# Final layernorm scaling of the MoE tile loop moved from the Pool engine to the Vector engine, one trip late, with its semaphore counts

A Trainium2 kernel in raw Bass, reviewed for correctness before it was run.

## The reference

~~~python
import numpy as np
import jax
import jax.numpy as jnp
def _softmax(x, axis=-1):
    return jax.nn.softmax(x, axis=axis)
def _gelu(x):
    return jax.nn.gelu(x, approximate=True)
def _silu(x):
    return jax.nn.silu(x)
def _sigmoid(x):
    return jax.nn.sigmoid(x)
def _layernorm(x, axis=-1, eps=1e-05):
    m = jnp.mean(x, axis=axis, keepdims=True)
    v = jnp.var(x, axis=axis, keepdims=True)
    return (x - m) / jnp.sqrt(v + eps)
def _scatter_add(tgt, idx, src, axis=0):
    return tgt.at[idx].add(src)
def _segment_sum(src, seg, n):
    return jax.ops.segment_sum(src, seg, n)
kernel_name = 'mk_seq_postln_d1_jaxref_r8_0e5d3e'
def setup_inputs(seed: int=0):
    np.random.seed(seed)
    _w = jnp.asarray
    def _L0_attn_setup():
        import jax, jax.numpy as jnp
        import numpy as np
        D_MODEL = 128
        N_HEADS = 16
        LATENT_HEADS = 8
        LATENT_DIM = 64
        N_LATENTS = 64
        WINDOW = 32
        HEAD_DIM = D_MODEL // N_HEADS
        LAT_HD = LATENT_DIM // LATENT_HEADS
        B, S = (2, 512)
        def _pool_to_latents(x):
            Bx, Sx, C = x.shape
            chunk = max(1, Sx // N_LATENTS)
            return x.reshape(Bx, N_LATENTS, chunk, C).mean(axis=2)
        def _local_window_attn(Q, K, V):
            Bx, H, Sx, D = Q.shape
            W = WINDOW
            nb = Sx // W
            Qb = Q.reshape(Bx, H, nb, W, D)
            Kp = jnp.pad(K, ((0, 0), (0, 0), (W, 0), (0, 0))).reshape(Bx, H, nb + 1, W, D)
            Vp = jnp.pad(V, ((0, 0), (0, 0), (W, 0), (0, 0))).reshape(Bx, H, nb + 1, W, D)
            Kw = jnp.concatenate([Kp[:, :, :-1], Kp[:, :, 1:]], axis=3)
            Vw = jnp.concatenate([Vp[:, :, :-1], Vp[:, :, 1:]], axis=3)
            i = jnp.arange(W)[:, None]
            j = jnp.arange(2 * W)[None, :]
            base = (j > i) & (j <= i + W)
            blk0 = (jnp.arange(nb) > 0)[:, None, None] | (j >= W)[None, :, :]
            mask = base[None, :, :] & blk0
            sc = jnp.einsum('bhnid,bhnjd->bhnij', Qb, Kw) / np.sqrt(D).astype(np.float32)
            sc = jnp.where(mask[None, None], sc, -jnp.inf)
            p = jax.nn.softmax(sc, axis=-1)
            out = jnp.einsum('bhnij,bhnjd->bhnid', p, Vw)
            return out.reshape(Bx, H, Sx, D)
        key = jax.random.key(seed)
        ks = jax.random.split(key, 11)
        std = 0.02
        w = lambda k, shp: jax.random.normal(k, shp, jnp.float32) * std
        return {'x': jax.random.normal(ks[0], (B, S, D_MODEL), jnp.float32), 'wq': w(ks[1], (D_MODEL, D_MODEL)), 'wk': w(ks[2], (D_MODEL, D_MODEL)), 'wv': w(ks[3], (D_MODEL, D_MODEL)), 'wgq': w(ks[4], (D_MODEL, LATENT_DIM)), 'wgk': w(ks[5], (D_MODEL, LATENT_DIM)), 'wgv': w(ks[6], (D_MODEL, LATENT_DIM)), 'r_out_w': w(ks[7], (LATENT_DIM, D_MODEL)), 'gate_local_w': w(ks[8], (N_HEADS, HEAD_DIM)), 'gate_remote_w': w(ks[9], (N_HEADS, HEAD_DIM)), 'w_out': w(ks[10], (D_MODEL, D_MODEL))}
    _L0_attn_in = _L0_attn_setup()
    def _L0_ffn_setup():
        import jax, jax.numpy as jnp
        import numpy as np
        HIDDEN = 128
        NUM_EXPERTS = 8
        TOP_K = 2
        B, S = (2, 256)
        key = jax.random.key(seed)
        k1, k2, k3, k4, k5 = jax.random.split(key, 5)
        d, dff, E = (HIDDEN, 4 * HIDDEN, NUM_EXPERTS)
        x = jax.random.normal(k1, (B, S, d), dtype=jnp.float32)
        W1 = jax.random.normal(k2, (E, d, dff), dtype=jnp.float32) * (1.0 / np.sqrt(d))
        b1 = jax.random.normal(k3, (E, dff), dtype=jnp.float32) * 0.01
        W2 = jax.random.normal(k4, (E, dff, d), dtype=jnp.float32) * (1.0 / np.sqrt(dff))
        b2 = jax.random.normal(k5, (E, d), dtype=jnp.float32) * 0.01
        return {'x': x, 'W1': W1, 'b1': b1, 'W2': W2, 'b2': b2}
    _L0_ffn_in = _L0_ffn_setup()
    _d = {'L0_attn_x': _L0_attn_in['x'], 'L0_attn_wq': _L0_attn_in['wq'], 'L0_attn_wk': _L0_attn_in['wk'], 'L0_attn_wv': _L0_attn_in['wv'], 'L0_attn_wgq': _L0_attn_in['wgq'], 'L0_attn_wgk': _L0_attn_in['wgk'], 'L0_attn_wgv': _L0_attn_in['wgv'], 'L0_attn_r_out_w': _L0_attn_in['r_out_w'], 'L0_attn_gate_local_w': _L0_attn_in['gate_local_w'], 'L0_attn_gate_remote_w': _L0_attn_in['gate_remote_w'], 'L0_attn_w_out': _L0_attn_in['w_out'], 'L0_ffn_W1': _L0_ffn_in['W1'], 'L0_ffn_b1': _L0_ffn_in['b1'], 'L0_ffn_W2': _L0_ffn_in['W2'], 'L0_ffn_b2': _L0_ffn_in['b2']}
    _x0 = _d['L0_attn_x']
    _d['L0_attn_x'] = jax.random.normal(jax.random.fold_in(jax.random.key(seed), 1), (4, 512, 128), dtype=_x0.dtype)
    del _x0
    return _d
def reference(L0_attn_x, L0_attn_wq, L0_attn_wk, L0_attn_wv, L0_attn_wgq, L0_attn_wgk, L0_attn_wgv, L0_attn_r_out_w, L0_attn_gate_local_w, L0_attn_gate_remote_w, L0_attn_w_out, L0_ffn_W1, L0_ffn_b1, L0_ffn_W2, L0_ffn_b2):
    def _L0_attn_ref(x, wq, wk, wv, wgq, wgk, wgv, r_out_w, gate_local_w, gate_remote_w, w_out):
        import jax, jax.numpy as jnp
        import numpy as np
        D_MODEL = 128
        N_HEADS = 16
        LATENT_HEADS = 8
        LATENT_DIM = 64
        N_LATENTS = 64
        WINDOW = 32
        HEAD_DIM = D_MODEL // N_HEADS
        LAT_HD = LATENT_DIM // LATENT_HEADS
        B, S = (2, 512)
        def _pool_to_latents(x):
            Bx, Sx, C = x.shape
            chunk = max(1, Sx // N_LATENTS)
            return x.reshape(Bx, N_LATENTS, chunk, C).mean(axis=2)
        def _local_window_attn(Q, K, V):
            Bx, H, Sx, D = Q.shape
            W = WINDOW
            nb = Sx // W
            Qb = Q.reshape(Bx, H, nb, W, D)
            Kp = jnp.pad(K, ((0, 0), (0, 0), (W, 0), (0, 0))).reshape(Bx, H, nb + 1, W, D)
            Vp = jnp.pad(V, ((0, 0), (0, 0), (W, 0), (0, 0))).reshape(Bx, H, nb + 1, W, D)
            Kw = jnp.concatenate([Kp[:, :, :-1], Kp[:, :, 1:]], axis=3)
            Vw = jnp.concatenate([Vp[:, :, :-1], Vp[:, :, 1:]], axis=3)
            i = jnp.arange(W)[:, None]
            j = jnp.arange(2 * W)[None, :]
            base = (j > i) & (j <= i + W)
            blk0 = (jnp.arange(nb) > 0)[:, None, None] | (j >= W)[None, :, :]
            mask = base[None, :, :] & blk0
            sc = jnp.einsum('bhnid,bhnjd->bhnij', Qb, Kw) / np.sqrt(D).astype(np.float32)
            sc = jnp.where(mask[None, None], sc, -jnp.inf)
            p = jax.nn.softmax(sc, axis=-1)
            out = jnp.einsum('bhnij,bhnjd->bhnid', p, Vw)
            return out.reshape(Bx, H, Sx, D)
        Bx, Sx, _ = x.shape
        chunk = max(1, Sx // N_LATENTS)
        Q = (x @ wq).reshape(Bx, Sx, N_HEADS, HEAD_DIM).transpose(0, 2, 1, 3)
        K = (x @ wk).reshape(Bx, Sx, N_HEADS, HEAD_DIM).transpose(0, 2, 1, 3)
        V = (x @ wv).reshape(Bx, Sx, N_HEADS, HEAD_DIM).transpose(0, 2, 1, 3)
        local = _local_window_attn(Q, K, V)
        GQ = (x @ wgq).reshape(Bx, Sx, LATENT_HEADS, LAT_HD).transpose(0, 2, 1, 3)
        GK = _pool_to_latents(x @ wgk).reshape(Bx, N_LATENTS, LATENT_HEADS, LAT_HD).transpose(0, 2, 1, 3)
        GV = _pool_to_latents(x @ wgv).reshape(Bx, N_LATENTS, LATENT_HEADS, LAT_HD).transpose(0, 2, 1, 3)
        lsc = jnp.einsum('bhsd,bhnd->bhsn', GQ, GK) / np.sqrt(LAT_HD).astype(np.float32)
        lmask = jnp.arange(N_LATENTS)[None, :] <= (jnp.arange(Sx) // chunk)[:, None]
        lsc = jnp.where(lmask[None, None], lsc, -jnp.inf)
        lp = jax.nn.softmax(lsc, axis=-1)
        rem = jnp.einsum('bhsn,bhnd->bhsd', lp, GV)
        rem = rem.transpose(0, 2, 1, 3).reshape(Bx, Sx, LATENT_DIM) @ r_out_w
        rem = rem.reshape(Bx, Sx, N_HEADS, HEAD_DIM).transpose(0, 2, 1, 3)
        gl = jax.nn.sigmoid(jnp.einsum('bhsd,hd->bhs', Q, gate_local_w))[..., None]
        gr = jax.nn.sigmoid(jnp.einsum('bhsd,hd->bhs', Q, gate_remote_w))[..., None]
        out = gl * local + gr * rem
        out = out.transpose(0, 2, 1, 3).reshape(Bx, Sx, D_MODEL)
        return out @ w_out
    def _L0_ffn_ref(x, W1, b1, W2, b2):
        import jax, jax.numpy as jnp
        import numpy as np
        HIDDEN = 128
        NUM_EXPERTS = 8
        TOP_K = 2
        B, S = (2, 256)
        Bm, Sm, d = x.shape
        E = W1.shape[0]
        x_flat = x.reshape(-1, d)
        h = jnp.mod(x_flat[:, :TOP_K].sum(axis=1).astype(jnp.int32), E)
        sel = jnp.stack([h, jnp.mod(h + 1, E)], axis=1)
        def step(acc, params):
            e, W1e, b1e, W2e, b2e = params
            w = jnp.any(sel == e, axis=1).astype(x.dtype) / TOP_K
            y = jnp.maximum(x_flat @ W1e + b1e, 0.0) @ W2e + b2e
            return (acc + w[:, None] * y, None)
        init = jnp.zeros_like(x_flat)
        out_flat, _ = jax.lax.scan(step, init, (jnp.arange(E), W1, b1, W2, b2))
        return out_flat.reshape(Bm, Sm, d)
    x = L0_attn_x
    x = _layernorm(x + _L0_attn_ref(x, L0_attn_wq, L0_attn_wk, L0_attn_wv, L0_attn_wgq, L0_attn_wgk, L0_attn_wgv, L0_attn_r_out_w, L0_attn_gate_local_w, L0_attn_gate_remote_w, L0_attn_w_out), axis=-1)
    x = _layernorm(x + _L0_ffn_ref(x, L0_ffn_W1, L0_ffn_b1, L0_ffn_W2, L0_ffn_b2), axis=-1)
    return x
_drawn_inputs = setup_inputs
def setup_inputs(seed=0):
    import zlib
    import numpy as np
    out = dict(_drawn_inputs(seed))
    spreads = {}
    factors = {'L0_attn_wq': 8.0,
     'L0_attn_wk': 7.371,
     'L0_attn_wv': 3.114,
     'L0_attn_wgq': 8.0,
     'L0_attn_wgk': 8.0,
     'L0_attn_wgv': 7.367,
     'L0_attn_r_out_w': 7.57,
     'L0_attn_gate_local_w': 8.0,
     'L0_attn_gate_remote_w': 8.0,
     'L0_attn_w_out': 2.752,
     'L0_ffn_b1': 8.0,
     'L0_ffn_b2': 8.0}
    for name, (base, spread) in spreads.items():
        noise = np.random.default_rng([zlib.crc32(name.encode()), seed]).standard_normal(out[name].shape)
        drawn = base * np.exp(spread * noise) if base else spread * noise
        out[name] = jnp.asarray(drawn.astype(out[name].dtype))
    for name, factor in factors.items():
        out[name] = (out[name] * factor).astype(out[name].dtype)
    return out
~~~

## The kernel before

This version passed the check below.

Parts that the change does not touch are left out, as marked.

~~~python
from contextlib import ExitStack
import concourse.bass as bass
from concourse import mybir
ALU = mybir.AluOpType
ACT = mybir.ActivationFunctionType
AX = mybir.AxisListType
F32 = mybir.dt.float32
BF16 = mybir.dt.bfloat16
I32 = mybir.dt.int32
U32 = mybir.dt.uint32
P = 128
NEG = -1.0e30
ROUND = 12582912.0
def bass_windowed_latent_attention_hash_moe(
    nc, x, wq, wk, wv, wgq, wgk, wgv, r_out_w, gate_l, gate_r, w_out, W1, b1, W2, b2, out, seg,
):
    NB, S, D = x.shape
    H, HD = gate_l.shape
    LD = wgq.shape[1]
    LH = LD // HD
    W = 32
    NL = 64
    CH = S // NL
    E, _, F = W1.shape
    FC = F // P
    KT_ = S // P
    T = NB * KT_
    BLK = P // W
    HP = H // 2
    LP = LH // 2
    PW = 2 * HD + 2
    SCALE = float(HD) ** -0.5
    EPS = 1e-5
    SEG = seg.shape[0] // E
    BA = FC // 2
    RING = 4
    XW = D + 1
    with ExitStack() as ctx:
        def sb(name, shape, dt=F32):
            return ctx.enter_context(nc.sbuf_tensor(name, shape, dt))
        def bank(name, dt=F32):
            return ctx.enter_context(nc.psum_tensor(name, [P, 512], dt))
        def sem(name):
            return ctx.enter_context(nc.semaphore(name))
# ... lines 45 to 62 left out
        KT = sb("KT", [P, 2, S])
        QT = sb("QT", [P, 2, S])
# ... lines 65 to 67 left out
        GQT = sb("GQT", [P, 2, S])
# ... lines 69 to 104 left out
        pos = sb("pos", [P, T], U32)
        padrows = sb("padrows", [P, XW])
        Z = E
        tiles = sb("tiles", [1, 4, Z + E + 1])
# ... lines 109 to 116 left out
        xs = sb("xs", [P, XW])
        xk = sb("xk", [P, RING * XW])
        xsT = sb("xsT", [P, P])
        ha = sb("ha", [P, FC, P])
        hb = sb("hb", [P, FC, P])
        ysum = sb("ysum", [P, D])
        y2 = sb("y2", [P, D])
        st2 = sb("st2", [P, 6])
        mv2 = sb("mv2", [P, 2])
        rstd2 = sb("rstd2", [P, 1])
        yo = sb("yo", [P, D])
        idx = sb("idx", [P, 1], U32)
        bS = [bank(f"bS{j}") for j in range(3)]
# ... lines 130 to 194 left out
        bn2 = sem("bn2")
        yo_ok = sem("yo_ok")
        out_in = sem("out_in")
        rs1 = sem("rs1")
        rs2 = sem("rs2")
        idx_ok = sem("idx_ok")
        chunks = [range(b * KT_, (b + 1) * KT_) for b in range(NB - 1)] + [range(T - KT_, T - 2), range(T - 2, T)]
        def others(t):
# ... lines 203 to 224 left out
        def expand(eng, dst, src, mask, n):
            return eng.tensor_tensor(
                dst, src.unsqueeze(1).to_broadcast([src.shape[0], n, src.shape[1]]),
                mask.unsqueeze(2).to_broadcast([src.shape[0], n, src.shape[1]]), ALU.mult)
        def ahead(eng, *sems, by=1):
            for s in sems:
                eng.sem_inc(s, by)
        @block.sync
        def _(sp):
# ... lines 234 to 248 left out
            sp.dma_start(seg.rearrange("(e s) w -> s e w", e=E)[0:P, :, :],
                         padrows[:].unsqueeze(1).to_broadcast([P, E, XW])).then_inc(padded, 16)
            for b in range(NB):
                sp.wait_ge(x_in[b], 16)
# ... lines 253 to 256 left out
            tail = load_table(sp, tail_table, [0], tails_ok, E * SEG - P)
            first = [0] + load_table(sp, tile_table, [1], table_ok, T + E)
            sp.wait_ge(scattered, 16 * T)
            def load(row, k):
                sp.dma_start(xs[:], seg[bass.ds(row, P), :]).then_inc(tile_in, 16)
                sp.dma_start(xk[:, bass.ds((k % RING) * XW, XW)], seg[bass.ds(row, P), :]).then_inc(kept, 16)
            for e in range(E):
                if e > 0:
                    tail += load_table(sp, tail_table, [e], tails_ok, E * SEG - P)
                    first += load_table(sp, tile_table, [e + 1], table_ok, T + E)
                with sp.Fori(first[e], first[e + 1]) as k:
                    sp.wait_ge(xT_up, k + 1)
                    sp.wait_ge(idx_ok, k + 1)
                    i = nc.s_assert_within(k - first[e], 0, T - 1,
                                           skip_runtime_bounds_check_because="a group has at most all T tiles")
                    load(nc.s_assert_within(tail[e] - i * P, 0, E * SEG - P,
                                            skip_runtime_bounds_check_because="rows of no token precede a group's"), k)
            sp.wait_ge(xT_up, first[E] + 1)
            sp.dma_start(xs[:], seg[(E - 1) * SEG:(E - 1) * SEG + P, :]).then_inc(tile_in, 16)
        @block.gpsimd
        def _(pool):
            count = [0]
            def link(ins):
                count[0] += 1
                ins.then_inc(pool_step, 1)
                pool.wait_ge(pool_step, count[0])
            def keep(v, base, pattern, mult, fill=0.0):
                link(nc.gpsimd.affine_select(out=v, in_=v, compare_op=ALU.is_ge, fill=fill, base=base,
                                             pattern=pattern, channel_multiplier=mult))
            link(nc.gpsimd.memset(ident[:], 0.0))
            nc.gpsimd.affine_select(out=ident[:], in_=ident[:], compare_op=ALU.not_equal, fill=1.0, base=0,
# ... lines 288 to 303 left out
            v = sel_l[0:W, :].rearrange("r (n q) -> r n q", q=W)
            link(nc.gpsimd.affine_select(out=v, in_=v, compare_op=ALU.not_equal, fill=1.0, base=0,
                                         pattern=[[0, BLK], [-1, W]], channel_multiplier=1))
            v = sel_l[W:2 * W, 0:W]
            link(nc.gpsimd.affine_select(out=v, in_=v, compare_op=ALU.not_equal, fill=1.0, base=0,
                                         pattern=[[-1, W]], channel_multiplier=1))
            keep(neg_l[0:W, :, :], -1, [[0, 2], [1, 2 * W]], -1, NEG)
            nc.gpsimd.affine_select(out=neg_l[0:W, :, :], in_=neg_l[0:W, :, :], compare_op=ALU.is_ge, fill=NEG, base=W,
                                    pattern=[[0, 2], [-1, 2 * W]], channel_multiplier=1).then_inc(masks_ok, 1)
            def latent_masks():
                nc.gpsimd.memset(neg_r[:], 0.0)
                link(nc.gpsimd.memset(sel_r[:], 0.0))
                link(nc.gpsimd.memset(sel_r[0:P // CH, :], 1.0))
                keep(sel_r[0:P // CH, :], 0, [[1, P]], -CH)
                keep(sel_r[0:P // CH, :], CH - 1, [[-1, P]], CH)
                nc.gpsimd.affine_select(
                    out=neg_r[0:P // CH, :, :], in_=neg_r[0:P // CH, :, :], compare_op=ALU.is_ge, fill=NEG, base=0,
                    pattern=[[P // CH, KT_], [-1, NL]], channel_multiplier=1).then_inc(masks_ok, 1)
            def routing_constants():
                nc.gpsimd.memset(ones[:], 1.0)
                link(nc.gpsimd.memset(before[:], 1.0))
                keep(before[:], -1, [[1, P]], -1)
                link(nc.gpsimd.memset(padrows[:], 0.0))
                nc.gpsimd.iota(padrows[:, D:XW].bitcast(I32), pattern=[[0, 1]], base=T * P,
                               channel_multiplier=0).then_inc(pad_ok, 1)
                link(nc.gpsimd.iota(eint[:, 0:E], pattern=[[SEG, E]], base=P, channel_multiplier=0))
                link(nc.gpsimd.iota(eint[:, E:], pattern=[[1, E]], base=-3 * E, channel_multiplier=0))
                link(nc.gpsimd.tensor_copy(efl[:], eint[:]))
                link(nc.gpsimd.tensor_copy(nextrow[:], efl[:, 0:E]))
                link(nc.gpsimd.iota(x1[:, :, D].bitcast(I32), pattern=[[P, T]], base=0, channel_multiplier=1))
            def gate_columns():
                pool.wait_ge(g_in, 32)
                for q in range(2):
                    nc.gpsimd.tensor_scalar(gmat[:, q * H:(q + 1) * H], blk16[:], gcol[:, q:q + 1], None,
                                            ALU.mult).then_inc(gmat_ok, 1)
            def expand_k(b):
                pool.wait_ge(pj_free, pj[("K", b)] + 1)
                expand(nc.gpsimd, Kx[:, b % 2, :, W:], KT[:, b % 2, :], slot4[:], 4).then_inc(kx_done, 1)
            def expand_q(b):
                pool.wait_ge(pj_free, pj[("Q", b)] + 1)
                expand(nc.gpsimd, Qg[:, b % 2, :, :], QT[:, b % 2, :], group4[:], 4).then_inc(qg_done, 1)
            def expand_gk(b):
                pool.wait_ge(pj_free, pj[("G", b)] + 1)
                expand(nc.gpsimd, GKx[:, b % 2, :, :], GKs[:, b % 2, :], blk16[:, 0:LH], LH).then_inc(gk_done, 1)
            def layernorm(t):
                q = t % 2
                pool.wait_ge(stats, t + 1)
                link(nc.gpsimd.tensor_scalar(rstd[:, q, :], mv[:, q, 1:2], EPS, None, ALU.add))
                ins = nc.gpsimd.tensor_tensor(rstd[:, q, :], rstd[:, q, :], half[:, 0:1], ALU.pow)
                if t == T - 1:
                    ins.then_inc(rstd_ok, 1)
                    return
                link(ins)
                nc.gpsimd.tensor_scalar(x1[:, t, 0:D], y[:, q, :], mv[:, q, 0:1], rstd[:, q, :],
                                        ALU.subtract, ALU.mult).then_inc(ln_done, 1)
            def scatter(c):
                pool.wait_ge(placed, c + 1)
                if c == 0:
                    pool.wait_ge(padded, 16)
                for t in chunks[c]:
                    pool.wait_ge(ln_done, t + 1)
                    nc.gpsimd.indirect_dma_start(seg, bass.IndirectOffsetOnAxis(ap=pos[:, t:t + 1], axis=0),
                                                 x1[:, t, :], None).then_inc(scattered, 16)
            pool.wait_ge(pj_free, pj[("Q", 0)] + 1)
            expand(nc.gpsimd, Qg[:, 0, :, 0:P], QT[:, 0, 0:P], group4[:], 4).then_inc(qg_done, 1)
            latent_masks()
            gate_columns()
            expand_gk(0)
            expand(nc.gpsimd, Qg[:, 0, :, P:], QT[:, 0, P:], group4[:], 4).then_inc(qg_done, 1)
            routing_constants()
            for t in range(T + 3):
                b, k = divmod(t, KT_)
                if t >= 3:
                    layernorm(t - 3)
                if b + 1 < NB and k < 3:
                    (expand_k, expand_q, expand_gk)[k](b + 1)
                if t == 1:
                    pool.wait_ge(b2_in, 16)
                    nc.gpsimd.tensor_tensor(b2s[:, 0:E - 1, :], b2r[:, 0:E - 1, :], b2r[:, 1:E, :],
                                            ALU.add).then_inc(b2_ok, 1)
                    nc.gpsimd.tensor_tensor(b2s[:, E - 1, :], b2r[:, E - 1, :], b2r[:, 0, :], ALU.add).then_inc(b2_ok, 1)
                if k == 0 and 2 <= b <= NB:
                    scatter(b - 2)
            scatter(NB - 1)
            scatter(NB)
            ahead(pool, idx_ok, yo_ok, rs1, rs2, by=RING)
            first = [0] + load_table(pool, tile_table, range(1, E + 1), table_ok, T + E)
            def store(rows):
                nc.gpsimd.indirect_dma_start(
                    out.rearrange("b s d -> (b s) d"), bass.IndirectOffsetOnAxis(ap=idx[:], axis=0), rows, None,
                    bounds_check=T * P - 1, oob_is_err=False).then_inc(out_in, 16)
            link(nc.gpsimd.tensor_copy(idx[:], padrows[:, D:XW].bitcast(U32)))
            store(padrows[:, 0:D])
            for e in range(E):
                with pool.Fori(first[e], first[e + 1]) as k:
                    pool.wait_ge(bn2, k + 1)
                    nc.gpsimd.tensor_tensor(rstd2[:], mv2[:, 1:2], half[:, 1:2], ALU.add).then_inc(rs1, 1)
                    pool.wait_ge(rs1, k + 1 + RING)
                    nc.gpsimd.tensor_tensor(rstd2[:], rstd2[:], half[:, 0:1], ALU.pow).then_inc(rs2, 1)
                    pool.wait_ge(rs2, k + 1 + RING)
                    pool.wait_ge(out_in, k * 16 + 16)
                    nc.gpsimd.tensor_copy(idx[:], xk[:, bass.ds((k % RING) * XW + D, 1)].bitcast(U32)).then_inc(idx_ok, 1)
                    nc.gpsimd.tensor_scalar(yo[:], y2[:], mv2[:, 0:1], rstd2[:, 0:1],
                                            ALU.subtract, ALU.mult).then_inc(yo_ok, 1)
                    pool.wait_ge(table_ok, 1)
                    pool.wait_ge(idx_ok, k + 1 + RING)
                    pool.wait_ge(yo_ok, k + 1 + RING)
                    store(yo[:])
            pool.wait_ge(table_ok, 1)
            pool.wait_ge(out_in, first[E] * 16 + 16)
        @block.scalar
        def _(act):
            act.dma_start(wk_s[:], wk).then_inc(wk_in, 16)
            act.dma_start(wq_s[:], wq).then_inc(wq_in, 16)
            def take(use):
                kind, n = use
                act.wait_ge(pj_ready, pj[use] + 1)
                q = n % 2
                src = early_bank.get(use, bJ)
                if kind == "xT":
                    i = nc.scalar.copy(xT[:, q, W:], src[:])
                elif kind == "K":
                    i = nc.scalar.copy(KT[:, q, :], src[:])
                elif kind == "Q":
                    i = nc.scalar.copy(QT[:, q, :], src[:])
                elif kind == "GQ":
                    i = nc.scalar.copy(GQT[:, q, :], src[:])
                elif kind == "B":
                    i = nc.scalar.copy(b1c[:], bJ[:, 0:E * FC])
                elif kind == "R":
                    if n >= 1:
                        act.wait_ge(placed, n)
                    m = (len(chunks[n]) + 1) * E
                    i = nc.scalar.copy(ranks[:].rearrange("p k e -> p (k e)")[:, 0:m], bJ[:, 0:m])
                elif kind == "V":
                    if n >= 2:
                        act.wait_ge(pv_done, 3 * (n - 1))
                    for c in range(2):
                        h = slice(64 * c, 64 * c + 64)
                        i = nc.scalar.copy(Vx[h, q, :, :, c * HD:(c + 1) * HD],
                                           bJ[h, 0:BLK * D // 2].rearrange("p (n a d) -> p n a d", n=BLK, d=HD))
                else:
                    nc.scalar.mul(GKs[:, q, :], src[:, 0:NL], 1.0 / CH)
                    for c in range(2):
                        h = slice(64 * c, 64 * c + 64)
                        nc.scalar.mul(GVx[h, q, :, c * HD:(c + 1) * HD],
                                      src[h, NL:NL + LD // 2].rearrange("p (a d) -> p a d", d=HD),
                                      1.0 / CH)
                    i = nc.scalar.activation(gex[:, q, :, :],
                                             src[:, P:P + KT_ * 2 * H].rearrange("p (k g) -> p k g", k=KT_),
                                             ACT.Exp, scale=-1.0)
                i.then_inc(pj_free, 1)
            def exp(t, j):
                act.wait_ge(shifted, 3 * t + j + 1)
                v = Pr[:, t % 2, j, :]
                nc.scalar.activation(v, v, ACT.Exp, scale=SCALE).then_inc(exped, 1)
            def turned_copy(t, j):
                u = 3 * t + j
                act.wait_ge(turned, u + 1)
                if t >= 1:
                    act.wait_ge(pv_done, u - 2)
                nc.scalar.copy(PTs[:, j, :, :], bT[u % 2][:].rearrange("p (c q) -> p c q", c=4)).then_inc(turned_out, 1)
            act.wait_ge(ident_ok, 1)
            nc.scalar.activation(warm[:], ident[0:1, 0:1], ACT.Exp)
            act.wait_ge(vconst_ok, 1)
            for use in first_uses:
                take(use)
            for t in range(T + 3):
                for j in range(2):
                    if 1 <= t <= T:
                        turned_copy(t - 1, j)
                if t >= 3:
                    act.wait_ge(attT_up, t - 2)
                    nc.scalar.copy(attT[:], aT).then_inc(attT_out, 1)
                if t < T:
                    take(("V", t))
                    for use in early_uses if t == 0 else []:
                        take(use)
                    exp(t, 0)
                    exp(t, 1)
                if 1 <= t <= T:
                    turned_copy(t - 1, 2)
                if 2 <= t < T + 2:
                    act.wait_ge(remT_up, t - 1)
                    nc.scalar.copy(remT[:], rT).then_inc(remT_out, 1)
                for use in others(t):
                    take(use)
                if t < T:
                    exp(t, 2)
            take(("R", NB))
            ahead(act, relu_a)
            first = [0] + load_table(act, tile_table, range(1, E + 1), table_ok, T + E)
            for e in range(E):
                a = (e + 1) % E
                with act.Fori(first[e], first[e + 1]) as k:
                    act.wait_ge(up_a, k + 1)
                    act.wait_ge(down, k + 1)
# ... lines 501 to 508 left out
        def _(dve):
# ... lines 510 to 534 left out
            def shift(t, j):
# ... lines 536 to 541 left out
                nc.vector.tensor_tensor(Pr[:, t % 2, j, :].rearrange("p (h k) -> p h k", h=8), s,
                                        mx[:, j, :].unsqueeze(2).to_broadcast([P, 8, 2 * W]),
                                        ALU.subtract).then_inc(shifted, 1)
            def normalise(t):
                q, b, k = t % 2, t // KT_, t % KT_
# ... lines 547 to 549 left out
                link(nc.vector.tensor_tensor(grs[:, q, :], rs[:, q, 0:HP, :].rearrange("p a c -> p (a c)"),
                                             gat[:, b % 2, k, 0:H], ALU.mult))
                nc.vector.tensor_tensor(
                    loc[:, q, :].rearrange("p (a c d) -> p a c d", c=2, d=HD),
                    pv[:, 0:HP, 0:2 * HD].rearrange("p a (c d) -> p a c d", c=2),
                    grs[:, q, :].rearrange("p (a c) -> p a c", c=2).unsqueeze(3).to_broadcast([P, HP, 2, HD]), ALU.mult)
                nc.vector.tensor_tensor(
                    rem[:, q, 0:LD].rearrange("p (a c d) -> p a c d", c=2, d=HD),
                    pv[:, HP:, 0:2 * HD].rearrange("p a (c d) -> p a c d", c=2),
                    rs[:, q, HP:, :].unsqueeze(3).to_broadcast([P, LP, 2, HD]), ALU.mult).then_inc(normed, 1)
            def gate(t):
                q, b, k = t % 2, t // KT_, t % KT_
# ... lines 562 to 564 left out
                link(nc.vector.tensor_tensor(
                    att0[:].rearrange("p (h d) -> p h d", d=HD), rM.rearrange("p (h d) -> p h d", d=HD),
                    gat[:, b % 2, k, H:].unsqueeze(2).to_broadcast([P, H, HD]), ALU.mult))
                nc.vector.tensor_tensor(att[:], att0[:], loc[:, q, :], ALU.add).then_inc(gated, 1)
            def residual(t):
# ... lines 570 to 578 left out
            def mark_rounded(c):
# ... lines 580 to 583 left out
                link(nc.vector.tensor_scalar(near[:, 0:m], tsum[:, 0:m], ROUND, -ROUND, ALU.add, ALU.add))
                link(nc.vector.tensor_tensor(off[:, 0:m], near[:, 0:m], tsum[:, 0:m], ALU.subtract))
            def mark_truncated(c):
                m = len(chunks[c])
                nc.vector.tensor_scalar(over[:, 0:m], off[:, 0:m], 0.0, None, ALU.is_gt)
                link(nc.vector.tensor_scalar(frac[:, 0:m], off[:, 0:m], 0.0, None, ALU.not_equal))
                link(nc.vector.tensor_tensor(near[:, 0:m], near[:, 0:m], over[:, 0:m], ALU.subtract))
                link(nc.vector.scalar_tensor_tensor(frac[:, 0:m], tsum[:, 0:m], 0.0, frac[:, 0:m], ALU.is_lt, ALU.mult))
                link(nc.vector.tensor_tensor(near[:, 0:m], near[:, 0:m], frac[:, 0:m], ALU.add))
            def mark_group(c):
                m = len(chunks[c])
                link(nc.vector.tensor_scalar(off[:, 0:m], near[:, 0:m], 1.0 / E, 3.0 - 0.5 + 0.5 / E, ALU.mult, ALU.add))
                link(nc.vector.tensor_scalar(off[:, 0:m], off[:, 0:m], ROUND, -ROUND, ALU.add, ALU.add))
                link(nc.vector.scalar_tensor_tensor(near[:, 0:m], off[:, 0:m], -float(E), near[:, 0:m],
                                                    ALU.mult, ALU.add))
                nc.vector.tensor_tensor(onehot[:, 0:m, :], near[:, 0:m].unsqueeze(2).to_broadcast([P, m, E]),
                                        efl[:, E:].unsqueeze(1).to_broadcast([P, m, E]),
                                        ALU.is_equal).then_inc(marked, 1)
            def mark(c):
                mark_rounded(c)
                mark_truncated(c)
                mark_group(c)
            def place(c):
                m = len(chunks[c])
                dve.wait_ge(marked, c + 1)
                dve.wait_ge(pj_free, pj[("R", c)] + 1)
                link(nc.vector.tensor_tensor(cand[:, 0:m, :], ranks[:, 0:m, :],
                                             nextrow[:].unsqueeze(1).to_broadcast([P, m, E]), ALU.add))
                link(nc.vector.tensor_tensor(cand[:, 0:m, :], cand[:, 0:m, :], onehot[:, 0:m, :], ALU.mult))
                link(nc.vector.tensor_reduce(posf[:, 0:m], cand[:, 0:m, :], AX.X, ALU.add))
                link(nc.vector.tensor_tensor(nextrow[:], nextrow[:], ranks[:, m, :], ALU.add))
                nc.vector.tensor_copy(pos[:, chunks[c].start:chunks[c].stop], posf[:, 0:m]).then_inc(placed, 1)
            def count_tiles():
                link(nc.vector.tensor_scalar(tiles[:, 3, 0:E], nextrow[0:1, :], -float(P), None, ALU.add))
                nc.vector.tensor_copy(tail_table[:], tiles[:, 3, 0:E]).then_inc(tails_ok, 1)
                n, m = tiles[:, 0, :], tiles[:, 1, :]
                link(nc.vector.tensor_tensor(m[:, Z + 1:], nextrow[0:1, :], efl[0:1, 0:E], ALU.subtract))
                link(nc.vector.tensor_scalar(m[:, Z + 1:], m[:, Z + 1:], 1.0 / P, 0.5 - 0.5 / P, ALU.mult, ALU.add))
                link(nc.vector.tensor_scalar(m[:, Z + 1:], m[:, Z + 1:], ROUND, -ROUND, ALU.add, ALU.add))
                link(nc.vector.tensor_scalar(n[:, Z + 1:], m[:, Z + 1:], 1.0, None, ALU.max))
                src, dst, d = n, m, 1
                while d <= E:
                    link(nc.vector.tensor_tensor(dst[:, Z:], src[:, Z:], src[:, Z - d:Z + E + 1 - d], ALU.add))
                    src, dst, d = dst, (tiles[:, 2, :] if dst is m else m), 2 * d
                nc.vector.tensor_copy(tile_table[:], src[:, Z:]).then_inc(table_ok, 1)
            pooled(0)
            dve.wait_ge(pj_free, pj[("K", 0)] + 1)
            dve.wait_ge(heads_ok, 1)
            for o in (slice(0, P), slice(P, S)):
                expand(nc.vector, Kx[:, 0, :, W + o.start:W + o.stop], KT[:, 0, o], slot4[:], 4).then_inc(kx_done, 1)
            for t in range(T + 3):
                b, k = divmod(t, KT_)
                if 2 <= t < T + 2:
                    normalise(t - 2)
                if t < T:
                    shift(t, 0)
                    if k == 1 and b + 1 < NB:
                        pooled(b + 1)
                    if k == 3 and 1 <= b < NB:
                        mark_rounded(b - 1)
                    shift(t, 1)
                    if k == 3 and 1 <= b < NB:
                        mark_truncated(b - 1)
                    if t == 0:
                        gates(0)
                    if k == 3 and b + 1 < NB:
                        gates(b + 1)
                if k == 0 and 2 <= b <= NB:
                    mark_group(b - 2)
                if t >= 3:
                    residual(t - 3)
                if t < T:
                    shift(t, 2)
                if 2 <= t < T + 2:
                    gate(t - 2)
                if t == T + 1:
                    mark(NB - 1)
                if k == 0 and 2 <= b <= NB:
                    place(b - 2)
            place(NB - 1)
            dve.wait_ge(rstd_ok, 1)
            q = (T - 1) % 2
            nc.vector.tensor_scalar(x1[:, T - 1, 0:D], y[:, q, :], mv[:, q, 0:1], rstd[:, q, :],
                                    ALU.subtract, ALU.mult).then_inc(ln_done, 1)
            mark(NB)
            place(NB)
            count_tiles()
            dve.wait_ge(b2_ok, 2)
            ahead(dve, xT_out, relu_b, biased, y_ok)
            first = [0] + load_table(dve, tile_table, range(1, E + 1), table_ok, T + E)
            def column_copy(k):
                dve.wait_ge(xT_up, k + 2)
                dve.wait_ge(up_b, k + 1)
                nc.vector.tensor_copy(xsT[:], bX[:, 0:P]).then_inc(xT_out, 1)
            column_copy(0)
            for e in range(E):
                a = (e + 1) % E
                with dve.Fori(first[e], first[e + 1]) as k:
                    dve.wait_ge(up_b, k + 2)
                    dve.wait_ge(down, k + 1)
                    for c in range(BA, FC):
                        nc.vector.tensor_scalar(hb[:, c, :], bC[:, c * P:(c + 1) * P], b1c[:, a * FC + c:a * FC + c + 1],
                                                0.0, ALU.add, ALU.max).then_inc(relu_b, 1)
                    column_copy(k + 1)
                    dve.wait_ge(down, k + 2)
                    nc.vector.tensor_tensor(ysum[:], bY[:, 0:D], b2s[:, e, :], ALU.add).then_inc(biased, 1)
                    dve.wait_ge(biased, k + 2)
                    dve.wait_ge(kept, k * 16 + 16)
                    dve.wait_ge(yo_ok, k + RING)
                    nc.vector.scalar_tensor_tensor(y2[:], ysum[:], 0.5, xk[:, bass.ds((k % RING) * XW, D)],
                                                   ALU.mult, ALU.add).then_inc(y_ok, 1)
                    dve.wait_ge(y_ok, k + 2)
                    nc.vector.bn_stats(st2[:], y2[:]).then_inc(bn1, 1)
                    dve.wait_ge(table_ok, 1)
                    dve.wait_ge(bn1, k + 1)
                    nc.vector.bn_aggr(mv2[:], st2[:]).then_inc(bn2, 1)
        @block.tensor
        def _(pe):
            mm = nc.tensor.matmul
            def half_heads(w, c):
                return w[:].rearrange("p (a c d) -> p a c d", c=2, d=HD)[:, :, c, :]
            def fill(use):
                kind, n = use
                if use in early_bank:
                    pe.wait_ge(pj_free, pj[("xT", 0)] + 1)
                elif use == ("V", 0):
                    pe.wait_ge(pj_free, pj[("xT", 0)] + 1)
                elif pj[use] >= 1:
                    pe.wait_ge(pj_free, pj[use])
                q = n % 2
                dst = early_bank.get(use, bJ)
                if kind == "xT":
                    pe.wait_ge(x_in[n], 16)
                    for i in range(KT_):
                        last = nc.tensor.transpose(bJ[:, i * P:(i + 1) * P], x_tok[:, n * KT_ + i, :], ident[:])
                elif kind == "K":
                    if n == 0:
                        pe.wait_ge(wk_in, 16)
                    last = mm(dst[:], wk_s[:], xT[:, q, W:], start=True, stop=True)
                elif kind == "Q":
                    if n == 0:
                        pe.wait_ge(wq_in, 16)
                    last = mm(dst[:], wq_s[:], xT[:, q, W:], start=True, stop=True)
                elif kind == "GQ":
                    if n == 0:
                        pe.wait_ge(wgq_in, 16)
                    last = mm(dst[:], wgq_s[:], xT[:, q, W:], start=True, stop=True)
                elif kind == "B":
                    pe.wait_ge(b_in, 16)
                    last = nc.tensor.transpose(bJ[:, 0:E * FC], b1r[:], ident[0:E * FC, 0:E * FC])
                elif kind == "R":
                    pe.wait_ge(marked, n + 1)
                    m = len(chunks[n])
                    oh = onehot[:].rearrange("p k e -> p (k e)")
                    mm(bJ[:, 0:m * E], before[:], oh[:, 0:m * E], start=True, stop=False, skip_group_check=True)
                    for i in range(1, m + 1):
                        last = mm(bJ[:, i * E:(m + 1) * E], ones[:], oh[:, 0:(m + 1 - i) * E], start=False,
                                  stop=(i == m), skip_group_check=True)
                elif kind == "G":
                    pe.wait_ge(xp_done, n + 1)
                    if n == 0:
                        pe.wait_ge(wg_in, 32)
                        pe.wait_ge(gmat_ok, 2)
                        pe.wait_ge(pj_free, pj[("Q", 0)] + 1)
                    mm(dst[:, 0:NL], wgk_s[:], xp[:, q, :], start=True, stop=True)
                    for r in range(BLK):
                        mm(dst[r * W:(r + 1) * W, NL:NL + LD // 2], xp[:, q, (r % 2) * W:(r % 2 + 1) * W],
                           half_heads(wgv_s, r // 2), start=True, stop=True)
                    for i in range(KT_):
                        last = mm(dst[:, P + i * 2 * H:P + (i + 1) * 2 * H], QT[:, q, i * P:(i + 1) * P], gmat[:],
                                  start=True, stop=True)
                else:
                    b, k = divmod(n, KT_)
                    for i in range(BLK):
                        o = k * P + i * W
                        for r in range(BLK):
                            w = o + (r % 2) * W
                            last = mm(bJ[r * W:(r + 1) * W, i * D // 2:(i + 1) * D // 2], xT[:, b % 2, w:w + W],
                                      half_heads(wv_s, r // 2), start=True, stop=True)
                last.then_inc(pj_ready, 1)
            def mask(t, j):
                if t == 0 and j != 1:
                    pe.wait_ge(masks_ok, 1 + j // 2)
                if t >= 1:
                    pe.wait_ge(shifted, 3 * t + j - 2)
                k = t % KT_
                if j < 2:
                    sel, neg = sel_l, neg_l[:, 1 if k == 0 else 0, :]
                else:
                    sel, neg = sel_r, neg_r[:, k, :]
                mm(bS[j][:], sel[:], neg.unsqueeze(1).to_broadcast([P, 8, 2 * W]),
                   start=True, stop=False, skip_group_check=True)
            def score_local(t, j):
                b, k = divmod(t, KT_)
                q = b % 2
                if t <= 1 and j == 0:
                    pe.wait_ge(kx_done, t + 1)
                    pe.wait_ge(qg_done, t + 1)
                elif k == 0 and j == 0:
                    pe.wait_ge(kx_done, b + 2)
                    pe.wait_ge(qg_done, b + 2)
                for g in range(2):
# ... lines 786 to 871 left out
            pe.wait_ge(f_in, 32)
            ahead(pe, xT_up, up_b, down)
            first = [0] + load_table(pe, tile_table, range(1, E + 1), table_ok, T + E)
            def columns(k):
                pe.wait_ge(tile_in, (k + 1) * 16)
# ... lines 877 to 879 left out
            for e in range(E):
                a = (e + 1) % E
                with pe.Fori(first[e], first[e + 1]) as k:
                    pe.wait_ge(xT_out, k + 2)
                    pe.wait_ge(relu_a, k * (FC + BA) + 1)
# ... lines 885 to 903 left out
_INS = ["L0_attn_x", "L0_attn_wq", "L0_attn_wk", "L0_attn_wv", "L0_attn_wgq", "L0_attn_wgk", "L0_attn_wgv",
        "L0_attn_r_out_w", "L0_attn_gate_local_w", "L0_attn_gate_remote_w", "L0_attn_w_out",
        "L0_ffn_W1", "L0_ffn_b1", "L0_ffn_W2", "L0_ffn_b2"]
def kernel(**inputs):
# ... lines 908 to 913 left out
    for name in _INS:
        a = _np.ascontiguousarray(inputs[name])
        arrays[f"in_{name}"] = a
        args.append(nc.dram_tensor(f"in_{name}", a.shape, _mybir.dt.from_np(a.dtype), kind="ExternalInput").ap())
    shape = inputs["L0_attn_x"].shape
    args.append(nc.dram_tensor("out0", shape, F32, kind="ExternalOutput").ap())
    n = shape[0] * shape[1]
    experts = inputs["L0_ffn_W1"].shape[0]
    args.append(nc.dram_tensor("groups", (experts * (n + P), P + 1), F32, kind="Internal").ap())
# ... lines 923 to 926 left out
~~~

## The change

The change takes the last step of each tile, `yo = (y2 - mean) * rstd`, off Pool and runs it on the Vector engine as `finish(k)`, which completes the previous trip's tile. The Vector engine then need not wait at once for Pool's reciprocal square root, because that latency falls under the next tile's relu and column copy. A second dummy store, a start value of `RING - 1` for `yo_ok`, and zeroed `y2`, `mv2` and `rstd2` absorb the one-trip shift. A last `finish(first[E])` drains the pipeline.

~~~diff
--- before.py
+++ after.py
@@ -385,33 +385,32 @@
                 if k == 0 and 2 <= b <= NB:
                     scatter(b - 2)
             scatter(NB - 1)
             scatter(NB)
-            ahead(pool, idx_ok, yo_ok, rs1, rs2, by=RING)
+            ahead(pool, idx_ok, rs1, rs2, by=RING)
             first = [0] + load_table(pool, tile_table, range(1, E + 1), table_ok, T + E)
             def store(rows):
                 nc.gpsimd.indirect_dma_start(
                     out.rearrange("b s d -> (b s) d"), bass.IndirectOffsetOnAxis(ap=idx[:], axis=0), rows, None,
                     bounds_check=T * P - 1, oob_is_err=False).then_inc(out_in, 16)
             link(nc.gpsimd.tensor_copy(idx[:], padrows[:, D:XW].bitcast(U32)))
             store(padrows[:, 0:D])
+            pool.wait_ge(out_in, 16)
+            store(padrows[:, 0:D])
             for e in range(E):
                 with pool.Fori(first[e], first[e + 1]) as k:
                     pool.wait_ge(bn2, k + 1)
                     nc.gpsimd.tensor_tensor(rstd2[:], mv2[:, 1:2], half[:, 1:2], ALU.add).then_inc(rs1, 1)
                     pool.wait_ge(rs1, k + 1 + RING)
                     nc.gpsimd.tensor_tensor(rstd2[:], rstd2[:], half[:, 0:1], ALU.pow).then_inc(rs2, 1)
-                    pool.wait_ge(rs2, k + 1 + RING)
-                    pool.wait_ge(out_in, k * 16 + 16)
+                    pool.wait_ge(out_in, k * 16 + 32)
                     nc.gpsimd.tensor_copy(idx[:], xk[:, bass.ds((k % RING) * XW + D, 1)].bitcast(U32)).then_inc(idx_ok, 1)
-                    nc.gpsimd.tensor_scalar(yo[:], y2[:], mv2[:, 0:1], rstd2[:, 0:1],
-                                            ALU.subtract, ALU.mult).then_inc(yo_ok, 1)
                     pool.wait_ge(table_ok, 1)
                     pool.wait_ge(idx_ok, k + 1 + RING)
                     pool.wait_ge(yo_ok, k + 1 + RING)
                     store(yo[:])
             pool.wait_ge(table_ok, 1)
-            pool.wait_ge(out_in, first[E] * 16 + 16)
+            pool.wait_ge(out_in, first[E] * 16 + 32)
         @block.scalar
         def _(act):
             act.dma_start(wk_s[:], wk).then_inc(wk_in, 16)
             act.dma_start(wq_s[:], wq).then_inc(wq_in, 16)
@@ -669,13 +668,21 @@
             place(NB)
             count_tiles()
             dve.wait_ge(b2_ok, 2)
             ahead(dve, xT_out, relu_b, biased, y_ok)
+            ahead(dve, yo_ok, by=RING - 1)
+            for v in (y2[:], mv2[:], rstd2[:]):
+                link(nc.vector.memset(v, 0.0))
             first = [0] + load_table(dve, tile_table, range(1, E + 1), table_ok, T + E)
             def column_copy(k):
                 dve.wait_ge(xT_up, k + 2)
                 dve.wait_ge(up_b, k + 1)
                 nc.vector.tensor_copy(xsT[:], bX[:, 0:P]).then_inc(xT_out, 1)
+            def finish(k):
+                dve.wait_ge(rs2, k + RING)
+                dve.wait_ge(out_in, k * 16 + 16)
+                nc.vector.tensor_scalar(yo[:], y2[:], mv2[:, 0:1], rstd2[:, 0:1],
+                                        ALU.subtract, ALU.mult).then_inc(yo_ok, 1)
             column_copy(0)
             for e in range(E):
                 a = (e + 1) % E
                 with dve.Fori(first[e], first[e + 1]) as k:
@@ -684,20 +691,21 @@
                     for c in range(BA, FC):
                         nc.vector.tensor_scalar(hb[:, c, :], bC[:, c * P:(c + 1) * P], b1c[:, a * FC + c:a * FC + c + 1],
                                                 0.0, ALU.add, ALU.max).then_inc(relu_b, 1)
                     column_copy(k + 1)
+                    finish(k)
                     dve.wait_ge(down, k + 2)
                     nc.vector.tensor_tensor(ysum[:], bY[:, 0:D], b2s[:, e, :], ALU.add).then_inc(biased, 1)
                     dve.wait_ge(biased, k + 2)
                     dve.wait_ge(kept, k * 16 + 16)
-                    dve.wait_ge(yo_ok, k + RING)
                     nc.vector.scalar_tensor_tensor(y2[:], ysum[:], 0.5, xk[:, bass.ds((k % RING) * XW, D)],
                                                    ALU.mult, ALU.add).then_inc(y_ok, 1)
                     dve.wait_ge(y_ok, k + 2)
                     nc.vector.bn_stats(st2[:], y2[:]).then_inc(bn1, 1)
                     dve.wait_ge(table_ok, 1)
                     dve.wait_ge(bn1, k + 1)
                     nc.vector.bn_aggr(mv2[:], st2[:]).then_inc(bn2, 1)
+            finish(first[E])
         @block.tensor
         def _(pe):
             mm = nc.tensor.matmul
             def half_heads(w, c):
~~~

## The check

The check is the build for the chip, then a run in the instruction-level simulator with its race detector on. The run must end, and the outputs must be finite and agree with the reference within bounds. The ways it can end:

A. it passes
B. a data race: two accesses to the same memory (SBUF, PSUM or DRAM) that nothing orders, a PSUM bank conflict among them
C. a semaphore race: a wait that different increments can meet, or an increment or clear that is not ordered with a wait and can change what the wait sees
D. deadlock or hang: instructions wait on each other for ever, whether the build finds the cycle, the simulator stops, or the run times out
E. NaN or inf turns up in an output or on the way
F. wrong values: finite, but they differ from the reference by more than the check allows
G. a read of memory that was never written or still holds another tile's data, or an access out of bounds
H. the build refuses the kernel: no space, an operand or instruction that the hardware rules do not allow, or a check of the builder such as low-precision accumulation
I. the chip stops the program with an error

## The review, before the run

Let N = `first[E]`.

**`yo_ok`.** Only the Vector engine increments it: 3 from `ahead(dve, yo_ok, by=RING - 1)`, then one per `finish`. After `finish(k)` it reads k+4. Pool trip k waits `k + 1 + RING` = k+5, so it needs `finish(k+1)`, which scales the y2 of trip k. `finish(0)` yields zeros that are never stored. The last Pool trip, N-1, needs N+4, and `finish(first[E])` supplies it.

**`rs2`.** It starts at 4 and reads j+5 after Pool trip j. `finish(k)` waits k+4, which is Pool trip k-1. At k=0 the initial 4 is enough. Pool no longer waits on `rs2` itself. Its next write of `rstd2`, in trip k+1, follows its `yo_ok` wait, and so follows `finish(k+1)`, which waited for `rs2` and read `rstd2`. In trip 0 Pool's write follows `wait_ge(bn2, 1)`. That increment comes from a Vector instruction issued after `finish(0)`, with completed waits between.

**`out_in`.** The two dummy stores give 32, and trip j's store brings it to 16j+48.
- `finish(k)` overwrites the yo of `finish(k-1)`, which trip k-2 stores. That store completes at 16k+16, exactly the wait.
- Pool overwrites `idx` in trip k after 16k+32, the completion of store k-1.
- The total is 16(N+2) = 16N+32, matching the final wait.
- Stores never overlap: `pool.wait_ge(out_in, 16)` separates the dummies, and each trip waits for every earlier store. Partial counts of two DMAs therefore cannot mix, the hazard that the Trainium skill's "DMA: Bandwidth & Descriptors" describes for a shared semaphore.
- The dummy rows carry index T*P, above `bounds_check=T * P - 1`, so they are dropped as before.

**`y2`, `mv2`, `st2`.** Removing `dve.wait_ge(yo_ok, k + RING)` is the place that deserves the least trust.
- The reader of `y2` is now on the same engine and earlier in the trip. The `biased` instruction and its wait lie between `finish(k)` and the new write. The passing kernel already relies on a later Vector instruction's completion covering an earlier one: in `mark_truncated`, `over` carries no link of its own.
- `finish(k)` reads `mv2` from `bn_aggr` of trip k-1. The Trainium skill's "VectorE: DVE Perf Modes" says program order alone does not make such a read safe. Here the chain is bn2, Pool's wait on bn2, rs1, rs2, then the wait in `finish`.
- The same chain orders Pool's read of `mv2`, and `bn_aggr`'s read of `st2`, before they are overwritten.
- `y_ok` is waited for in trip k-1, so `y2` is complete.

**Ring `xk`.** SP reloads a slot after `idx_ok` ≥ k+1, which is the idx copy of trip k-4. That copy still follows bn2 of that trip, and so the Vector engine's read of the slot. Pool still learns that `kept` has landed through bn2.

**Deadlock.**
- Pool trip k-1 raises rs2 before it blocks on `finish(k)`, so `finish(k)` can proceed.
- Store k-2 needs only `finish(k-1)`, in the previous Vector trip.
- The idx copy of trip k-4 needs store k-5, and so `finish(k-4)`, which precedes the bn2 it already waited for. SP's reload gains no new cycle.
- `finish(0)` needs only Pool's prologue, which does not depend on the Vector loop.
- Trips across expert boundaries use one continuous k.

**Uninitialised reads.** `finish(0)` reads `y2`, `mv2` and `rstd2`, all set by linked memsets. It computes (0-0)*0, which is finite.

**Operands and build.** The Vector engine already runs the same `tensor_scalar` form on `x1` for tile T-1. Both pointer scalars are fp32, and all operands start at partition 0. In the loop, `k + RING` and `k * 16 + 16` were already used on this engine. After the loop, arithmetic on `first[E]` has precedents on Pool and SP.

**Numerics.** The formula and fp32 dtype are unchanged, and only the engine differs.

Chances: A 85%, B 4%, C 3%, D 3%, E 1%, F 1%, G 1%, H 1%, I 1%.

Forecast: A

## The result

The version passed the check.

## An earlier try

An earlier version of this change failed with a semaphore race:

~~~text
SemaphoreRace: DVE (I-2715) waits for semaphore $169 out_in >= 16, which can be met by Pool (I-833) (incremented it to 16) and also by Pool (I-836) (incremented it to 32): on hardware the wait may pass after either.
~~~

From that version to this one:

~~~diff
--- before.py
+++ after.py
@@ -388,30 +388,31 @@
             scatter(NB)
             ahead(pool, idx_ok, rs1, rs2, by=RING)
             first = [0] + load_table(pool, tile_table, range(1, E + 1), table_ok, T + E)
             def store(rows):
                 nc.gpsimd.indirect_dma_start(
                     out.rearrange("b s d -> (b s) d"), bass.IndirectOffsetOnAxis(ap=idx[:], axis=0), rows, None,
                     bounds_check=T * P - 1, oob_is_err=False).then_inc(out_in, 16)
             link(nc.gpsimd.tensor_copy(idx[:], padrows[:, D:XW].bitcast(U32)))
             store(padrows[:, 0:D])
+            pool.wait_ge(out_in, 16)
             store(padrows[:, 0:D])
             for e in range(E):
                 with pool.Fori(first[e], first[e + 1]) as k:
                     pool.wait_ge(bn2, k + 1)
                     nc.gpsimd.tensor_tensor(rstd2[:], mv2[:, 1:2], half[:, 1:2], ALU.add).then_inc(rs1, 1)
                     pool.wait_ge(rs1, k + 1 + RING)
                     nc.gpsimd.tensor_tensor(rstd2[:], rstd2[:], half[:, 0:1], ALU.pow).then_inc(rs2, 1)
                     pool.wait_ge(out_in, k * 16 + 32)
                     nc.gpsimd.tensor_copy(idx[:], xk[:, bass.ds((k % RING) * XW + D, 1)].bitcast(U32)).then_inc(idx_ok, 1)
                     pool.wait_ge(table_ok, 1)
                     pool.wait_ge(idx_ok, k + 1 + RING)
-                    pool.wait_ge(yo_ok, k + 2)
+                    pool.wait_ge(yo_ok, k + 1 + RING)
                     store(yo[:])
             pool.wait_ge(table_ok, 1)
             pool.wait_ge(out_in, first[E] * 16 + 32)
         @block.scalar
         def _(act):
             act.dma_start(wk_s[:], wk).then_inc(wk_in, 16)
             act.dma_start(wq_s[:], wq).then_inc(wq_in, 16)
             def take(use):
                 kind, n = use
@@ -662,18 +663,19 @@
             dve.wait_ge(rstd_ok, 1)
             q = (T - 1) % 2
             nc.vector.tensor_scalar(x1[:, T - 1, 0:D], y[:, q, :], mv[:, q, 0:1], rstd[:, q, :],
                                     ALU.subtract, ALU.mult).then_inc(ln_done, 1)
             mark(NB)
             place(NB)
             count_tiles()
             dve.wait_ge(b2_ok, 2)
             ahead(dve, xT_out, relu_b, biased, y_ok)
+            ahead(dve, yo_ok, by=RING - 1)
             for v in (y2[:], mv2[:], rstd2[:]):
                 link(nc.vector.memset(v, 0.0))
             first = [0] + load_table(dve, tile_table, range(1, E + 1), table_ok, T + E)
             def column_copy(k):
                 dve.wait_ge(xT_up, k + 2)
                 dve.wait_ge(up_b, k + 1)
                 nc.vector.tensor_copy(xsT[:], bX[:, 0:P]).then_inc(xT_out, 1)
             def finish(k):
                 dve.wait_ge(rs2, k + RING)
~~~

## Which parts matter

Each of these was run through the same check:

- the change without its part at lines 397 to 407 (from `for e in range(E):`) of the kernel before: failed with a data race ("RaceCondition: Single-core race (core 0) / READ(yo) without proper synchronization with prior op WRITE(yo) which is Pool instruction #131, but this READ is only synchronized with Pool instructions through #130. The current op is SDMA packets on SWDGE queue 0 (qPoolDynamic) engines 0,1,2,3,4,5,6,7,8,9,10,11,12,13,14,15 (#18 on engine 0). / Prior Instruction I-864 :  PL TensorScalarPtr out=[dt.float32@yo_set:[[128, 128], [1, 128]]] in=[dt.float32@y2_set:[[128, 128], [1, 128]], dt.float32@mv2_set:[[2, 128], [1, 1]], dt.float32@rstd2_set:[[1, 128], [1, 1]]] ")
- the change without its part at lines 413 to 413 (from `pool.wait_ge(out_in, first[E] * 16 + 16)`) of the kernel before: passed the check

## Why

The move leaves `mv2` and `rstd2` shared by two engines, `yo` handed from the Vector engine to Pool's store, and `y2` on the Vector engine alone. The result rests on three semaphores that now count one trip apart. Let N stand for `first[E]`.

**`out_in`, the riskiest count.** The dummy stores bring it to 16 and 32, and the store of trip j brings it to 16j+48. `finish(k)` waits with `dve.wait_ge(out_in, k * 16 + 16)`, which is the completion of store k-2, the last reader of the `yo` that `finish(k)` overwrites. That wait is well defined if no later store is issued before Pool has waited for the store that it counts.

Two lines keep the stores serial. `pool.wait_ge(out_in, 16)` stands between the dummies, and `pool.wait_ge(out_in, k * 16 + 32)` stands before each trip's store and is the completion of store k-1. The earlier try lacked the first line and failed with a semaphore race: the Vector engine's wait `>= 16` could be met by either of two Pool increments, to 16 and to 32. On the chip one DMA raises its semaphore in parts, so two stores in flight can fill one count together.

**`yo_ok`.** It starts at 3 through `ahead(dve, yo_ok, by=RING - 1)`, and `finish(k)` brings it to k+4. Pool trip k waits for `k + 1 + RING`, which is k+5, so `finish(k+1)` must have run, and that scales the `y2` of trip k. A start of `RING` would let Pool store after `finish(k)`, one tile early (not run).

The earlier try waited for `k + 2` with no such start. That also selects `finish(k+1)`. The reported race names only `out_in`, and both changes went in together, so no run shows whether the `yo_ok` shift was needed.

**One writer of `yo`.** Removing the scaling from Pool matters to the count as well as to the data. With the part at lines 397 to 407 left out, Pool's `tensor_scalar` into `yo` stays (the part also holds the loop's new `out_in` wait and, beginning where it does, the second dummy store, so the run does not isolate the scaling), and the check reports a data race: the store's read of `yo` is ordered with Pool instructions only through #130, while the write is #131. The code shows why: `yo_ok` is then raised by both engines, so the store's wait no longer proves that Pool's own write is done.

**`rstd2` and `mv2`.** `finish(k)` waits for `k + RING` on `rs2`, which Pool reaches in trip k-1 through the `pow` with `.then_inc(rs2, 1)`. That `pow` lies behind `bn2` and `rs1`, so the wait also orders the Vector engine's own `bn_aggr` result. Pool may drop its `rs2` wait because no Pool instruction reads the result of the `pow` any more. Its next write comes after a `yo_ok` wait that `finish` must have met.

**`y2`.** The removed `dve.wait_ge(yo_ok, k + RING)` is replaced by engine order. `finish(k)` comes before the `biased` instruction, and `dve.wait_ge(biased, k + 2)` stands before the new write.

**No cycle.** In Pool's trip k, `rs2` is raised before the waits on `out_in` and `yo_ok`, and the `out_in` count that `finish(k+1)` waits for is the store of trip k-1. `finish(k+1)` therefore never needs a Pool line that sits behind the wait it serves.

**The final wait.** With `first[E] * 16 + 16` kept, the check still passed. That value is 16N+16, which the last Pool trip has already waited for before its store, so the old wait would not cover the last store. The run shows only that the check does not depend on the `+ 32`.

The evidence also leaves open whether the three memsets are needed. A run without them is not shown.

## On a chip

The simulator pass does not show a gain in speed: an fp32 SBUF-to-SBUF `tensor_scalar` can run in a 2-port mode that locks GpSimd out of the shared port and holds up descriptor generation for Pool's indirect stores, as the Trainium skill's "SBUF — State Buffer" states. That the dummy rows are dropped on a chip as they are in the run rests only on the code's `bounds_check` and `oob_is_err=False`.

## The review in hindsight

The forecast was right. The deciding step was the `out_in` count, above all "`pool.wait_ge(out_in, 16)` separates the dummies, and each trip waits for every earlier store." That line is what the earlier try lacked when it met its semaphore race, and the review tied it to the correct hazard of a shared DMA semaphore.

The `yo_ok` step also holds: it began with "Only the Vector engine increments it", which is the property that the run with Pool's scaling left in place breaks.

The review named the removed `yo_ok` wait around `y2` as the place of least trust. The two failing runs named `out_in` and `yo`, which the review had already closed with numbers, so the ranking did no harm; no run shown leaves out the order around `y2`.

## What to carry to other kernels

When work moves to another engine and a second engine starts waiting on a DMA semaphore, list the value after every store and check that no store beyond the count waited for is in flight together with one that it counts, warm-up stores included. Adding a dummy increment to shift a count can itself make a wait ambiguous. When the writer of a buffer changes, confirm that each wait on the semaphore that announces it still proves that the write is done, above all if more than one engine raises it. A passing run does not prove a final drain wait is large enough; compare its value with what the last trip already waited for.
